# A change to a kernel

A Trainium2 kernel in Tile for eight cores. Each change is traced through the code before it is run; then its result is given, and at the end why.

## The inputs

From the reference program:

~~~python
kernel_name = 'mk_seq_preln_d1_jaxref_r8_c805de'
~~~

The reference program's inputs, by name, type and shape, before any split over the cores:

~~~text
L0_attn_x: bfloat16 [8, 512, 128]
L0_attn_ln0_g: bfloat16 [128]
L0_attn_ln0_b: bfloat16 [128]
L0_attn_ln1_g: bfloat16 [128]
L0_attn_ln1_b: bfloat16 [128]
L0_attn_time_decay: bfloat16 [128]
L0_attn_time_first: bfloat16 [128]
L0_attn_tm_k: bfloat16 [128]
L0_attn_tm_v: bfloat16 [128]
L0_attn_tm_r: bfloat16 [128]
L0_attn_Wk: bfloat16 [128, 128]
L0_attn_Wv: bfloat16 [128, 128]
L0_attn_Wr: bfloat16 [128, 128]
L0_attn_Wo: bfloat16 [128, 128]
L0_attn_cm_k: bfloat16 [128]
L0_attn_cm_r: bfloat16 [128]
L0_attn_Wck: bfloat16 [128, 512]
L0_attn_Wcv: bfloat16 [512, 128]
L0_attn_Wcr: bfloat16 [128, 128]
L0_ffn_ln1_g: bfloat16 [128]
L0_ffn_ln1_b: bfloat16 [128]
L0_ffn_ln2_g: bfloat16 [128]
L0_ffn_ln2_b: bfloat16 [128]
L0_ffn_Wq: bfloat16 [128, 128]
L0_ffn_Wk: bfloat16 [128, 128]
L0_ffn_Wv: bfloat16 [128, 128]
L0_ffn_Wo: bfloat16 [128, 128]
L0_ffn_Wg: bfloat16 [128, 8]
L0_ffn_W1: bfloat16 [8, 128, 512]
L0_ffn_b1: bfloat16 [8, 512]
L0_ffn_W2: bfloat16 [8, 512, 128]
L0_ffn_b2: bfloat16 [8, 128]
~~~

## The kernel

This version passes the check below.

~~~python
import concourse.bass as bass
import concourse.tile as tile
from concourse import mybir
from concourse.masks import make_identity
from concourse.libnrt import PhysicalAddress, get_dma_mask_from_physical, logical_to_physical_core_id
F32 = mybir.dt.float32
BF = mybir.dt.bfloat16
HF = mybir.dt.float16
ACT = mybir.ActivationFunctionType
ALU = mybir.AluOpType
T, C, FF, E, H = 512, 128, 512, 8, 16
EPS = 1e-5
SHIFT = 40.0
ZLO, ZHI = 1e-25, 1e30
def input_shard_spec():
    return {"L0_attn_x": (("core_a", "core_b", "hbm"), None, None)}
def kernel(tc, ins, outs):
    nc = tc.nc
    V, S, G, P = nc.vector, nc.scalar, nc.gpsimd, nc.tensor
    A = lambda n: ins["L0_attn_" + n]
    Fn = lambda n: ins["L0_ffn_" + n]
    out = outs[0]
    with tc.sbuf_pool(name="w", bufs=1) as wp, tc.sbuf_pool(name="a", bufs=1) as ap:
        def wt(shape, dt=BF, name=None):
            return wp.tile(shape, dt, name=name)
        def at(shape, dt=BF, name=None):
            return ap.tile(shape, dt, name=name)
        xtok = at([128, 4, 128], BF, "xtok")
        names = [("a", "ln0_g"), ("a", "ln0_b"), ("a", "tm_k"), ("a", "tm_v"), ("a", "tm_r"),
                 ("a", "time_decay"), ("a", "time_first")]
        names2 = [("a", "ln1_g"), ("a", "ln1_b"), ("a", "cm_k"), ("a", "cm_r"),
                  ("f", "ln1_g"), ("f", "ln1_b"), ("f", "ln2_g"), ("f", "ln2_b")]
        NV, NV2 = len(names), len(names2)
        vrow = wt([NV, 128], BF, "vrow")
        vrow2 = wt([NV2, 128], BF, "vrow2")
        src = {sn: (A(sn[1]) if sn[0] == "a" else Fn(sn[1])) for sn in names + names2}
        nc.sync.dma_start(out=xtok[:].rearrange("p (f k) c -> p f k c", f=2), in_=A("x")[0].rearrange("(f p k) c -> p f k c", f=2, k=2))
        for i in range(NV):
            nc.sync.dma_start(out=vrow[i:i + 1, :], in_=src[names[i]][:].unsqueeze(0))
        S.preload_act_table_set("natural_log_exp_and_others")
        def load(name, src, shape, eng):
            t = wt(shape, BF, name)
            eng.dma_start(out=t[:], in_=src)
            return t
        wk = load("wk", A("Wk")[:], [128, 128], G)
        ident = wt([128, 128], BF, "ident")
        make_identity(nc, ident[:])
        wr = load("wr", A("Wr")[:], [128, 128], nc.sync)
        wv = load("wv", A("Wv")[:], [128, 128], nc.sync)
        wo = load("wo", A("Wo")[:], [128, 128], G)
        for i in range(NV2):
            (nc.sync if i % 2 else G).dma_start(out=vrow2[i:i + 1, :], in_=src[names2[i]][:].unsqueeze(0))
        wck = load("wck", A("Wck")[:], [128, 512], nc.sync)
        wcr = load("wcr", A("Wcr")[:], [128, 128], G)
        wcv = load("wcv", A("Wcv")[:].rearrange("(c p) d -> p c d", p=128), [128, 4, 128], nc.sync)
        fq = load("fq", Fn("Wq")[:], [128, 128], nc.sync)
        fk = load("fk", Fn("Wk")[:], [128, 128], nc.sync)
        fv = load("fv", Fn("Wv")[:], [128, 128], nc.sync)
        fo = load("fo", Fn("Wo")[:], [128, 128], nc.sync)
        fg = load("fg", Fn("Wg")[:], [128, 8], nc.sync)
        b2 = load("b2", Fn("b2")[:], [8, 128], nc.sync)
        b1r = load("b1r", Fn("b1")[:].rearrange("e (c p) -> (e c) p", p=128), [32, 128], nc.sync)
        w1 = load("w1", Fn("W1")[:].rearrange("e d f -> d e f"), [128, 8, 512], nc.sync)
        w2 = load("w2", Fn("W2")[:].rearrange("e (c p) d -> p e c d", p=128), [128, 8, 4, 128], nc.sync)
        identh = wt([128, 128], HF, "identh")
        cm = wt([128, 128], BF, "cm")
        jm = wt([128, 128], BF, "jm")
        G.memset(jm[:], 1.0 / 128)
        eps1 = wt([128, 1], F32, "eps1")
        V.memset(eps1[:], EPS)
        eps2 = wt([128, 1], F32, "eps2")
        V.memset(eps2[:], EPS * EPS)
        c30 = wt([128, 1], F32, "c30")
        V.memset(c30[:], 30.0)
        every = at([128, 8, 512], BF, "every")
        vec = wt([128, 8], F32, "vec")
        vec2 = wt([128, 8], F32, "vec2")
        hm = wt([128, 4], F32, "hm")
        b1t = wt([128, 32], F32, "b1t")
        ctxT = at([128, 512], HF, "ctxT")
        xmT = at([128, 512], HF, "xmT")
        qT = at([128, 512], HF, "qT")
        kf = at([128, 512], HF, "kf")
        km = at([128, 4, 512], HF, "km")
        vaug = at([128, 4, 16, 9], HF, "vaug")
        ET = mybir.EngineType
        with tc.psum_pool(name="pm", bufs=8) as pm:
            def ps(shape=(128, 512), dt=F32):
                return pm.tile(list(shape), dt, name="ps")
            man = tc.manual_schedule(engines={ET.Activation, ET.DVE, ET.Pool, ET.PE})
            man.__enter__()
            st0 = at([128, 4, 6], F32, "st0")
            mv0 = at([128, 4, 2], F32, "mv0")
            for n in range(4):
                V.bn_stats(out=st0[:, n, :], in_=xtok[:, n, :])
            for n in range(4):
                V.bn_aggr(out=mv0[:, n, :], in_=st0[:, n, :])
            lr0 = at([128, 2, 4], F32, "lr0")
            r0 = at([128, 2, 4], F32, "r0")
            S.activation(out=lr0[:, 0, :], in_=mv0[:, :, 1], func=ACT.Ln, bias=eps2[:], scale=1.0 + EPS)
            S.activation(out=lr0[:, 1, :], in_=mv0[:, :, 1], func=ACT.Ln, bias=eps1[:], scale=1.0)
            S.activation(out=r0[:], in_=lr0[:], func=ACT.Exp, scale=-0.5)
            V.tensor_copy(out=identh[:], in_=ident[:])
            col = {sn: vec[:, i:i + 1] for i, sn in enumerate(names)}
            col.update({sn: vec2[:, i:i + 1] for i, sn in enumerate(names2)})
            xbt = at([128, 4, 128], HF, "xbt")
            for n in range(4):
                V.tensor_scalar(out=xbt[:, n, :], in0=xtok[:, n, :], scalar1=mv0[:, n, 0:1],
                                scalar2=r0[:, 0, n:n + 1], op0=ALU.subtract, op1=ALU.mult)
            pv = ps((128, 8), BF)
            P.transpose(pv[:, :NV], vrow[:], ident[:NV, :NV])
            V.tensor_copy(out=vec[:, :NV], in_=pv[:, :NV])
            dw = wt([128, 1], F32, "dw")
            S.activation(out=dw[:], in_=col[("a", "time_decay")], func=ACT.Exp)
            V.tensor_scalar(out=dw[:], in0=dw[:], scalar1=-1.0, scalar2=None, op0=ALU.mult)
            def mixw(w, t, n, tag, eng, eng2=None):
                wa = wt([128, n], HF, "wa" + tag)
                wb = wt([128, n], HF, "wb" + tag)
                if eng is S:
                    S.activation(out=wa[:], in_=w[:], func=ACT.Copy, scale=t)
                else:
                    eng.tensor_scalar(out=wa[:], in0=w[:], scalar1=t, scalar2=None, op0=ALU.mult)
                (eng2 or eng).tensor_tensor(out=wb[:], in0=w[:], in1=wa[:], op=ALU.subtract)
                return wa, wb
            wka, wkb = mixw(wk, col[("a", "tm_k")], 128, "k", V)
            wra, wrb = mixw(wr, col[("a", "tm_r")], 128, "r", S, G)
            wva, wvb = mixw(wv, col[("a", "tm_v")], 128, "v", S, G)
            xlt = at([128, 4, 128], HF, "xlt")
            xa = at([128, 514], HF, "xa")
            G.memset(xa[:, 0:2], 0.0)
            for f in range(2):
                px = ps((128, 2, 128), HF)
                for k in range(2):
                    n = 2 * f + k
                    P.transpose(px[:, k, :], xbt[:, n, :], identh[:])
                V.tensor_scalar(out=xa[:, 2 + 256 * f:258 + 256 * f].rearrange("c (p k) -> c k p", k=2), in0=px[:],
                                scalar1=col[("a", "ln0_g")], scalar2=col[("a", "ln0_b")], op0=ALU.mult, op1=ALU.add)
            pv2 = ps((128, 8), BF)
            P.transpose(pv2[:], vrow2[:], ident[:NV2, :NV2])
            V.tensor_copy(out=vec2[:], in_=pv2[:])
            def hv(t, f, o=0):
                return t[:, o + 256 * f:o + 256 * f + 256]
            def mix2(wa, wb, x, f, pt):
                P.matmul(pt, lhsT=wa, rhs=hv(x, f, 2), start=True, stop=False)
                P.matmul(pt, lhsT=wb, rhs=hv(x, f, 1), start=False, stop=True)
            pp = at([128, 512], F32, "pp")
            ar = at([128, 4, 512], HF, "ar")
            gg = at([128, 512], F32, "gg")
            G.memset(ar[:, 0, 0:1], 0.0)
            G.memset(gg[:, 0:1], 0.0)
            ku = at([128, 512], F32, "ku")
            e1 = at([128, 512], F32, "e1")
            e2 = at([128, 512], HF, "e2")
            ff = at([128, 2, 512], HF, "ff")
            vb = at([128, 512], HF, "vb")
            sr = at([128, 512], F32, "sr")
            srh = at([128, 512], HF, "srh")
            ab = at([128, 2, 514], HF, "ab")
            G.memset(ab[:, :, 0:2], 0.0)
            ev = at([128, 512], HF, "ev")
            fv2 = at([128, 512], HF, "fv2")
            den = at([128, 512], HF, "den")
            ld = at([128, 512], F32, "ld")
            rd = at([128, 512], HF, "rd")
            num = at([128, 512], HF, "num")
            rwkv = at([128, 512], HF, "rwkv")
            kp, vp, rp = [None] * 2, [None] * 2, [None] * 2
            HH = range(2)
            for f in HH:
                for lst, a_, b_ in ((kp, wka, wkb), (rp, wra, wrb), (vp, wva, wvb)):
                    lst[f] = ps((128, 256))
                    mix2(a_[:], b_[:], xa, f, lst[f][:])
            FS = [slice(0, 256), slice(256, 512)]
            LO, HI = (1, 256), (256, 512)
            def d_scan(f):
                V.tensor_tensor_scan(out=hv(pp, f), data0=dw[:].broadcast_to([128, 256]), data1=kp[f][:],
                                     initial=-1e38 if f == 0 else pp[:, 255:256], op0=ALU.add, op1=ALU.max)
            def d_ar(f):
                lo, hi = LO[f], HI[f]
                V.scalar_tensor_tensor(out=ar[:, 0, lo:hi], in0=pp[:, lo - 1:hi - 1], scalar=dw[:], in1=pp[:, lo:hi],
                                       op0=ALU.add, op1=ALU.subtract)
                V.tensor_tensor(out=hv(ar[:, 1, :], f), in0=kp[f][:], in1=hv(pp, f), op=ALU.subtract)
            def a_ku(f):
                S.activation(out=hv(ku, f), in_=kp[f][:], func=ACT.Identity, bias=col[("a", "time_first")])
            def p_gg(f):
                lo, hi = LO[f], HI[f]
                G.tensor_tensor(out=gg[:, lo:hi], in0=ku[:, lo:hi], in1=pp[:, lo - 1:hi - 1], op=ALU.subtract)
            def a_sig(f):
                S.activation(out=hv(sr, f), in_=rp[f][:], func=ACT.Relu, bias=c30[:])
                S.activation(out=hv(sr, f), in_=hv(sr, f), func=ACT.Exp, scale=-1.0, bias=c30[:])
            def a_sig2(f):
                S.activation(out=hv(sr, f), in_=hv(sr, f), func=ACT.Ln, bias=1.0)
                S.activation(out=hv(srh, f), in_=hv(sr, f), func=ACT.Exp, scale=-1.0)
            def a_e(f):
                S.activation(out=hv(e1, f), in_=hv(ar[:, 0, :], f), func=ACT.Exp)
                S.activation(out=hv(e2, f), in_=hv(ar[:, 1, :], f), func=ACT.Exp)
            def a_vb(f):
                S.activation(out=hv(vb, f), in_=vp[f][:], func=ACT.Copy)
            def d_bb(f):
                V.tensor_tensor_scan(out=hv(ab[:, 1, :], f, 2), data0=hv(e1, f), data1=hv(e2, f),
                                     initial=0.0 if f == 0 else ab[:, 1, 257:258], op0=ALU.mult, op1=ALU.add)
            def d_aa(f):
                V.tensor_tensor(out=hv(ev, f), in0=hv(e2, f), in1=hv(vb, f), op=ALU.mult)
                V.tensor_tensor_scan(out=hv(ab[:, 0, :], f, 2), data0=hv(e1, f), data1=hv(ev, f),
                                     initial=0.0 if f == 0 else ab[:, 0, 257:258], op0=ALU.mult, op1=ALU.add)
            def d_g(f):
                V.tensor_scalar(out=hv(ar[:, 2, :], f), in0=hv(gg, f), scalar1=-1.0, scalar2=0.0, op0=ALU.mult, op1=ALU.min)
                V.tensor_scalar(out=hv(ar[:, 3, :], f), in0=hv(gg, f), scalar1=0.0, scalar2=None, op0=ALU.min)
            def a_ff(f):
                S.activation(out=ff[:, :, FS[f]], in_=ar[:, 2:4, FS[f]], func=ACT.Exp)
            def p_fv(f):
                G.tensor_tensor(out=hv(fv2, f), in0=ff[:, 1, FS[f]], in1=hv(vb, f), op=ALU.mult)
            def d_den(f):
                V.tensor_tensor(out=hv(den, f), in0=ff[:, 0, FS[f]], in1=hv(ab[:, 1, :], f, 1), op=ALU.mult)
                V.tensor_tensor(out=hv(den, f), in0=hv(den, f), in1=ff[:, 1, FS[f]], op=ALU.add)
            def a_rd(f):
                S.activation(out=hv(ld, f), in_=hv(den, f), func=ACT.Ln)
                S.activation(out=hv(rd, f), in_=hv(ld, f), func=ACT.Exp, scale=-1.0)
            def d_num(f):
                V.tensor_tensor(out=hv(num, f), in0=ff[:, 0, FS[f]], in1=hv(ab[:, 0, :], f, 1), op=ALU.mult)
                V.tensor_tensor(out=hv(num, f), in0=hv(num, f), in1=hv(fv2, f), op=ALU.add)
                V.tensor_tensor(out=hv(num, f), in0=hv(num, f), in1=hv(srh, f), op=ALU.mult)
            def d_out(f):
                V.tensor_tensor(out=hv(rwkv, f), in0=hv(num, f), in1=hv(rd, f), op=ALU.mult)
            def p_xlt(n):
                G.tensor_scalar(out=xlt[:, n, :], in0=xtok[:, n, :], scalar1=mv0[:, n, 0:1],
                                scalar2=r0[:, 1, n:n + 1], op0=ALU.subtract, op1=ALU.mult)
            wm = ps((128, 2, 256))
            def warm(rhs, n):
                for _ in range(n // 2):
                    P.matmul(wm[:], lhsT=identh[:], rhs=rhs.unsqueeze(1).broadcast_to([128, 2, 256]), start=True, stop=True)
                for _ in range(n % 2):
                    P.matmul(wm[:, 0, :], lhsT=identh[:], rhs=rhs, start=True, stop=True)
            wom = wt([128, 1], F32, "wom")
            V.tensor_reduce(out=wom[:], in_=wo[:], axis=mybir.AxisListType.X, op=ALU.add)
            V.tensor_scalar(out=wom[:], in0=wom[:], scalar1=-1.0 / 128, scalar2=None, op0=ALU.mult)
            woc = wt([128, 128], HF, "woc")
            V.tensor_scalar(out=woc[:], in0=wo[:], scalar1=wom[:], scalar2=None, op0=ALU.add)
            a_ku(0)
            d_scan(0)
            a_sig(0)
            a_sig2(0)
            d_ar(0)
            warm(hv(ar[:, 1, :], 0), 5)
            a_e(0)
            warm(hv(e2, 0), 5)
            p_gg(0)
            p_xlt(0)
            p_xlt(1)
            d_scan(1)
            a_vb(0)
            a_ku(1)
            d_bb(0)
            d_ar(1)
            a_e(1)
            a_sig(1)
            warm(hv(e2, 1), 6)
            p_gg(1)
            p_xlt(2)
            p_xlt(3)
            d_aa(0)
            d_g(0)
            a_ff(0)
            warm(ff[:, 0, 0:256], 6)
            a_vb(1)
            wcra, wcrb = mixw(wcr, col[("a", "cm_r")], 128, "cr", S, G)
            p_fv(0)
            wcka, wckb = mixw(wck, col[("a", "cm_k")], 512, "ck", S, G)
            d_bb(1)
            d_den(0)
            warm(hv(den, 0), 6)
            a_rd(0)
            d_aa(1)
            d_g(1)
            a_ff(1)
            a_sig2(1)
            warm(ff[:, 0, 256:512], 5)
            d_num(0)
            warm(hv(num, 0), 1)
            p_fv(1)
            sq = at([128, 512], BF, "sq")
            lv = at([128, 512], F32, "lv")
            rs = at([128, 2, 512], F32, "rs")
            xh = at([128, 512], HF, "xh")
            xcm = at([128, 514], HF, "xcm")
            G.memset(xcm[:, 0:2], 0.0)
            s2 = at([128, 512], F32, "s2")
            sg = at([128, 512], HF, "sg")
            kk = at([128, 4, 512], HF, "kk")
            rk = at([128, 512], F32, "rk")
            hT = at([128, 512], HF, "hT")
            G.memset(vaug[:], 1.0)
            def rstd(var, f, i, scale, epst):
                S.activation(out=hv(lv, f), in_=var[:], func=ACT.Ln, bias=epst[:], scale=scale)
                S.activation(out=hv(rs[:, i, :], f), in_=hv(lv, f), func=ACT.Exp, scale=-0.5)
            tv = lambda t, k: t[:].rearrange("c (p k) -> c k p", k=2)[:, k, :]
            x1c, xx1, var1, kv = ([None] * 2 for _ in range(4))
            def lb1(f):
                x1c[f] = ps((128, 256))
                P.matmul(x1c[f][:], lhsT=woc[:], rhs=hv(rwkv, f), start=True, stop=False)
                for k in range(2):
                    P.matmul(tv(x1c[f], k), lhsT=xlt[:, 2 * f + k, :], rhs=identh[:], start=False, stop=(k == 1))
            def lb2a(f):
                S.activation(out=hv(sq, f), in_=x1c[f][:], func=ACT.Square)
            def lb2b(f):
                var1[f] = ps((128, 256))
                P.matmul(var1[f][:], lhsT=jm[:], rhs=hv(sq, f), start=True, stop=True)
            def lb3(f):
                V.tensor_tensor(out=hv(xh, f), in0=x1c[f][:], in1=hv(rs[:, 0, :], f), op=ALU.mult)
                V.tensor_scalar(out=hv(xcm, f, 2), in0=hv(xh, f), scalar1=col[("a", "ln1_g")],
                                scalar2=col[("a", "ln1_b")], op0=ALU.mult, op1=ALU.add)
            d_out(0)
            lb1(0)
            lb2a(0)
            warm(hv(num, 0), 4)
            lb2b(0)
            d_den(1)
            warm(hv(den, 1), 6)
            S.activation(out=hv(ld, 1), in_=hv(den, 1), func=ACT.Ln)
            S.activation(out=hv(lv, 0), in_=var1[0][:], func=ACT.Ln, bias=eps1[:], scale=1.0)
            S.activation(out=hv(rd, 1), in_=hv(ld, 1), func=ACT.Exp, scale=-1.0)
            S.activation(out=hv(rs[:, 0, :], 0), in_=hv(lv, 0), func=ACT.Exp, scale=-0.5)
            d_num(1)
            warm(hv(num, 1), 1)
            V.tensor_reduce(out=hm[:], in_=ident[:].rearrange("p (g j d) -> p j g d", g=4, j=4),
                            axis=mybir.AxisListType.XY, op=ALU.add)
            d_out(1)
            lb3(0)
            V.tensor_tensor(out=cm[:], in0=ident[:], in1=jm[:], op=ALU.subtract)
            lb1(1)
            man.__exit__(None, None, None)
            man = tc.manual_schedule(engines={ET.Activation, ET.DVE, ET.PE})
            man.__enter__()
            def xx(f):
                xx1[f] = ps((128, 256))
                P.matmul(xx1[f][:], lhsT=wo[:], rhs=hv(rwkv, f), start=True, stop=False)
                for k in range(2):
                    P.matmul(tv(xx1[f], k), lhsT=xlt[:, 2 * f + k, :], rhs=identh[:], start=False, stop=False)
                    P.matmul(tv(xx1[f], k), lhsT=xtok[:, 2 * f + k, :], rhs=ident[:], start=False, stop=(k == 1))
            pb = ps((128, 32), BF)
            P.transpose(pb[:], b1r[:], ident[:32, :32])
            rrp, kc = [None] * 2, {}
            def rr(f):
                rrp[f] = ps((128, 256))
                mix2(wcra[:], wcrb[:], xcm, f, rrp[f][:])
                kv[f] = ps((128, 256))
            def sgm(f):
                s2f = hv(s2, f)
                S.activation(out=s2f, in_=rrp[f][:], func=ACT.Relu, bias=c30[:])
                yield
                S.activation(out=s2f, in_=s2f, func=ACT.Exp, scale=-1.0, bias=c30[:])
                yield
                S.activation(out=s2f, in_=s2f, func=ACT.Ln, bias=1.0)
                yield
                S.activation(out=hv(sg, f), in_=s2f, func=ACT.Exp, scale=-1.0)
                yield
            def kcm(f, c):
                kc[f, c] = ps((128, 256))
                mix2(wcka[:, c * 128:(c + 1) * 128], wckb[:, c * 128:(c + 1) * 128], xcm, f, kc[f, c][:])
            def rl(f, c, sq_=True):
                kkv = hv(kk[:, c, :], f)
                if c in (0, 3):
                    V.tensor_scalar(out=kkv, in0=kc.pop((f, c))[:], scalar1=0.0, scalar2=None, op0=ALU.max)
                else:
                    S.activation(out=kkv, in_=kc.pop((f, c))[:], func=ACT.Relu)
                if sq_:
                    sqr(f, c)
            def sqr(f, c):
                kkv = hv(kk[:, c, :], f)
                V.tensor_tensor(out=kkv, in0=kkv, in1=kkv, op=ALU.mult)
            def kvm(f, c):
                P.matmul(kv[f][:], lhsT=wcv[:, c, :], rhs=hv(kk[:, c, :], f), start=(c == 0), stop=(c == 3))
            def c0a(f):
                V.tensor_tensor(out=hv(rk, f), in0=kv[f][:], in1=hv(sg, f), op=ALU.mult)
            def c0(f):
                V.tensor_tensor(out=hv(xmT, f), in0=hv(rk, f), in1=xx1[f][:], op=ALU.add)
            def c1(f, ps):
                xc2 = ps((128, 256))
                P.matmul(xc2[:], lhsT=cm[:], rhs=hv(xmT, f), start=True, stop=True)
                yield
                S.activation(out=hv(sq, f), in_=xc2[:], func=ACT.Square)
                var = ps((128, 256))
                P.matmul(var[:], lhsT=jm[:], rhs=hv(sq, f), start=True, stop=True)
                yield
                rstd(var, f, 0, 1.0 + EPS, eps2)
                V.tensor_tensor(out=hv(xh, f), in0=xc2[:], in1=hv(rs[:, 0, :], f), op=ALU.mult)
                V.tensor_scalar(out=hv(hT, f), in0=hv(xh, f), scalar1=col[("f", "ln1_g")],
                                scalar2=col[("f", "ln1_b")], op0=ALU.mult, op1=ALU.add)
                yield
            rr(0)
            kcm(0, 0)
            lb2a(1)
            kcm(0, 1)
            g0, g1, q0 = sgm(0), sgm(1), c1(0, ps)
            next(g0)
            lb2b(1)
            rl(0, 0)
            kcm(0, 2)
            kcm(0, 3)
            rl(0, 1)
            rstd(var1[1], 1, 0, 1.0, eps1)
            kvm(0, 0)
            lb3(1)
            next(g0)
            rl(0, 2)
            kvm(0, 1)
            rl(0, 3)
            next(g0)
            xx(0)
            rr(1)
            kcm(1, 0)
            kcm(1, 1)
            kvm(0, 2)
            next(g0)
            kvm(0, 3)
            next(g1)
            rl(1, 0, False)
            kcm(1, 2)
            kcm(1, 3)
            rl(1, 1, False)
            c0a(0)
            sqr(1, 0)
            c0(0)
            sqr(1, 1)
            next(g1)
            next(q0)
            rl(1, 2)
            kvm(1, 0)
            kvm(1, 1)
            next(q0)
            next(g1)
            rl(1, 3)
            kvm(1, 2)
            xx(1)
            kvm(1, 3)
            next(g1)
            c0a(1)
            c0(1)
            next(q0)
            V.tensor_copy(out=b1t[:], in_=pb[:])
            man.__exit__(None, None, None)
        zz = wt([1, 512], BF, "zz")
        G.memset(zz[:], 0.0)
        ones = wt([128, 1], BF, "ones")
        G.memset(ones[:], 1.0)
        I32 = mybir.dt.int32
        def tk(t, f, k):
            return t[:, 256 * f:256 * f + 256].rearrange("c (p k) -> c k p", k=2)[:, k, :]
        rz = at([128, 4, 16], F32, "rz")
        ctok = at([128, 4, 128], HF, "ctok")
        st2 = at([128, 4, 6], F32, "st2")
        mv2 = at([128, 4, 2], F32, "mv2")
        r2 = at([128, 4, 1], F32, "r2")
        ve = at([128, 4, 1], F32, "ve")
        mh = wt([128, 4, 1], F32, "mh")
        G.memset(mh[:], -0.5)
        xh2 = at([128, 4, 128], HF, "xh2")
        mT = at([128, 512], HF, "mT")
        top = at([128, 4, 8], F32, "top")
        ts = at([128, 4], F32, "ts")
        lgs = at([128, 4, 8], F32, "lgs")
        dl = at([128, 4, 8], F32, "dl")
        mk = at([128, 4, 8], F32, "mk")
        gate = at([128, 4, 8], F32, "gate")
        gateb = at([128, 4, 8], HF, "gateb")
        gT = at([8, 4, 128], HF, "gT")
        acc = at([128, 4, 128], F32, "acc")
        yo = at([128, 512], BF, "yo")
        ok = at([128, 2, 32], F32, "ok")
        okc = at([128, 1], F32, "okc")
        okb = at([128, 1], BF, "okb")
        rzi = at([128, 2, 32], F32, "rzi")
        flag = at([1, 1], mybir.dt.int32, "flag")
        hm16 = wt([128, 16], F32, "hm16")
        st1 = at([128, 4, 6], F32, "st1")
        mv1 = at([128, 4, 2], F32, "mv1")
        r1 = at([128, 4, 1], F32, "r1")
        ve1 = at([128, 4, 1], F32, "ve1")
        xl2t = at([128, 4, 128], HF, "xl2t")
        manual = {ET.Activation, ET.PE, ET.DVE, ET.Pool}
        with tc.psum_pool(name="psc", bufs=2) as psc, tc.sbuf_pool(name="et", bufs=6) as ep, \
                tc.sbuf_pool(name="hh", bufs=20) as hp:
            man = tc.manual_schedule(engines=manual)
            man.__enter__()
            def att_s(f, j, gp, kp_):
                sp = psc.tile([128, 2, 512], F32, name="sc")
                for gi in range(2):
                    g = 2 * gp + gi
                    for i in range(2):
                        kt = 2 * kp_ + i
                        P.matmul(sp[:, gi, 256 * i:256 * i + 256],
                                 lhsT=km[32 * g:32 * g + 32, j, kt * 128:(kt + 1) * 128],
                                 rhs=qT[32 * g:32 * g + 32, 256 * f:256 * f + 256], start=True, stop=True,
                                 tile_position=(32 * g, 0))
                et = ep.tile([128, 2, 512], BF, name="et")
                S.activation(out=et[:], in_=sp[:], func=ACT.Exp, scale=8.0 ** -0.5, bias=-SHIFT)
                return et
            def att_v(et, f, j, gp, kp_):
                for gi in range(2):
                    h = 4 * (2 * gp + gi) + j
                    for i in range(2):
                        ev_ = et[:, gi, 256 * i:256 * i + 256].rearrange("p (q k) -> p k q", k=2)
                        kt = 2 * kp_ + i
                        for k in range(2):
                            P.matmul(ctx[f][:, k, h, :], lhsT=ev_[:, k, :], rhs=vaug[:, kt, h, :],
                                     start=False, stop=(kt == 3), skip_group_check=True)
            def post(f, cx, tanh):
                ns = slice(2 * f, 2 * f + 2)
                x2 = ph((128, 2, 128))
                P.matmul(x2[:], lhsT=identh[:], rhs=xl2t[:, ns, :], start=True, stop=False, skip_group_check=True)
                V.reciprocal(out=rz[:, ns, :], in_=cx[:, :, :, 8])
                V.tensor_tensor(out=ctok[:, ns, :].rearrange("p a (h d) -> p (a h) d", d=8),
                                in0=cx[:, :, :, 0:8].rearrange("p a h d -> p (a h) d"),
                                in1=rz[:, ns, :].rearrange("p a h -> p (a h)").unsqueeze(2).broadcast_to([128, 32, 8]),
                                op=ALU.mult)
                V.tensor_copy(out=rzi[:, f, :].rearrange("p (a h) -> p a h", a=2), in_=cx[:, :, :, 8])
                yield
                pct = ph((128, 256), HF)
                for k in range(2):
                    P.transpose(pct[:, k * 128:(k + 1) * 128], ctok[:, 2 * f + k, :], identh[:])
                V.tensor_copy(out=ctxT[:, 256 * f:256 * f + 256], in_=pct[:])
                yield
                for k in range(2):
                    P.matmul(x2[:, k, :], lhsT=ctxT[:, 256 * f + 128 * k:256 * f + 128 * k + 128], rhs=fo[:],
                             start=False, stop=True, skip_group_check=True)
                for k in range(2):
                    V.bn_stats(out=st2[:, 2 * f + k, :], in_=x2[:, k, :])
                for k in range(2):
                    V.bn_aggr(out=mv2[:, 2 * f + k, :], in_=st2[:, 2 * f + k, :])
                V.tensor_scalar(out=ve[:, ns, :], in0=mv2[:, ns, 1:2], scalar1=EPS, scalar2=None, op0=ALU.add)
                G.tensor_tensor(out=r2[:, ns, :], in0=ve[:, ns, :], in1=mh[:, ns, :], op=ALU.pow)
                yield
                for k in range(2):
                    n = 2 * f + k
                    V.tensor_scalar(out=xh2[:, n, :], in0=x2[:, k, :], scalar1=mv2[:, n, 0:1], scalar2=r2[:, n, :],
                                    op0=ALU.subtract, op1=ALU.mult)
                yield
                pm2 = ph((128, 2, 128), HF)
                for k in range(2):
                    n = 2 * f + k
                    P.transpose(pm2[:, k, :], xh2[:, n, :], identh[:])
                V.tensor_scalar(out=mT[:, 256 * f:256 * f + 256], in0=pm2[:].rearrange("c k p -> c (k p)"),
                                scalar1=col[("f", "ln2_g")], scalar2=col[("f", "ln2_b")], op0=ALU.mult, op1=ALU.add)
                yield
                lg = ph((128, 2, 8))
                for k in range(2):
                    n = 2 * f + k
                    P.matmul(lg[:, k, :], lhsT=mT[:, n * 128:n * 128 + 128], rhs=fg[:], start=True, stop=True)
                V.tensor_copy(out=lgs[:, ns, :], in_=lg[:])
                for k in range(2):
                    V.max(out=top[:, 2 * f + k, :], in_=lgs[:, 2 * f + k, :])
                V.tensor_tensor(out=ts[:, ns], in0=top[:, ns, 0], in1=top[:, ns, 1], op=ALU.add)
                V.scalar_tensor_tensor(out=dl[:, ns, :], in0=lgs[:, ns, :], scalar=-2.0,
                                       in1=ts[:, ns].unsqueeze(2).broadcast_to([128, 2, 8]), op0=ALU.mult, op1=ALU.add)
                V.tensor_tensor(out=mk[:, ns, :], in0=lgs[:, ns, :],
                                in1=top[:, ns, 1].unsqueeze(2).broadcast_to([128, 2, 8]), op=ALU.is_ge)
                yield
                if tanh:
                    S.activation(out=dl[:, ns, :], in_=dl[:, ns, :], func=ACT.Tanh, scale=-0.5)
                    V.tensor_scalar(out=dl[:, ns, :], in0=dl[:, ns, :], scalar1=0.5, scalar2=0.5, op0=ALU.mult, op1=ALU.add)
                else:
                    V.tensor_scalar(out=dl[:, ns, :], in0=dl[:, ns, :], scalar1=30.0, scalar2=None, op0=ALU.min)
                    S.activation(out=dl[:, ns, :], in_=dl[:, ns, :], func=ACT.Exp)
                    V.tensor_scalar(out=dl[:, ns, :], in0=dl[:, ns, :], scalar1=1.0, scalar2=None, op0=ALU.add)
                    V.reciprocal(out=dl[:, ns, :], in_=dl[:, ns, :])
                V.tensor_tensor(out=gate[:, ns, :], in0=dl[:, ns, :], in1=mk[:, ns, :], op=ALU.mult)
                V.tensor_copy(out=gateb[:, ns, :], in_=gate[:, ns, :])
                yield
                pg = ph((8, 2, 128), HF)
                for k in range(2):
                    P.transpose(pg[:, k, :], gateb[:, 2 * f + k, :], identh[:])
                V.tensor_copy(out=gT[:, ns, :], in_=pg[:])
                yield
                pr = ph((128, 2, 128))
                for k in range(2):
                    P.matmul(pr[:, k, :], lhsT=identh[:], rhs=xl2t[:, 2 * f + k, :], start=True, stop=False)
                    P.matmul(pr[:, k, :], lhsT=ctxT[:, 256 * f + 128 * k:256 * f + 128 * k + 128], rhs=fo[:],
                             start=False, stop=False)
                    P.matmul(pr[:, k, :], lhsT=tk(xmT, f, k), rhs=identh[:], start=False, stop=False)
                    P.matmul(pr[:, k, :], lhsT=gT[:, 2 * f + k, :], rhs=b2[:], start=False, stop=True)
                V.tensor_copy(out=acc[:, ns, :], in_=pr[:])
            def okz():
                for f in range(2):
                    zv = rzi[:, f, :]
                    V.tensor_scalar(out=ok[:, f, :], in0=zv, scalar1=ZLO, scalar2=None, op0=ALU.is_ge)
                    V.scalar_tensor_tensor(out=ok[:, f, :], in0=zv, scalar=ZHI, in1=ok[:, f, :],
                                           op0=ALU.is_le, op1=ALU.mult)
                V.tensor_reduce(out=okc[:], in_=ok[:].rearrange("p f z -> p (f z)"), axis=mybir.AxisListType.X, op=ALU.add)
                V.tensor_copy(out=okb[:], in_=okc[:])
            def okm(ph):
                pf = ph((128, 32))
                P.matmul(pf[0:1, 0:1], lhsT=okb[:], rhs=ones[:], start=True, stop=True)
                V.tensor_copy(out=flag[:], in_=pf[0:1, 0:1])
            def fallback(ph, pcx, psc, post, held):
                V.tensor_reduce(out=hm16[:], in_=ident[:].rearrange("p (h d) -> p h d", d=8), axis=mybir.AxisListType.X,
                                op=ALU.add)
                ctxF = at([128, 4, 16, 9], F32, "ctxF")
                qm = at([128, 512], HF, "qm")
                nm = at([128, 4], F32, "nm")
                ee = at([128, 512], HF, "ee")
                eT = at([128, 4, 128], HF, "eT")
                with tc.For_i(0, 16, 1) as h:
                    V.tensor_scalar(out=qm[:], in0=qT[:], scalar1=hm16[:, bass.ds(h, 1)], scalar2=None, op0=ALU.mult)
                    for n in range(4):
                        s_ = psc.tile([128, 2, 512], F32, name="sc")
                        P.matmul(s_[:, 0, :], lhsT=tk(qm, n // 2, n % 2), rhs=kf[:], start=True, stop=True)
                        V.tensor_reduce(out=nm[:, n:n + 1], in_=s_[:, 0, :], axis=mybir.AxisListType.X, op=ALU.max)
                        V.tensor_scalar(out=nm[:, n:n + 1], in0=nm[:, n:n + 1], scalar1=-(8.0 ** -0.5), scalar2=None,
                                        op0=ALU.mult)
                        S.activation(out=ee[:], in_=s_[:, 0, :], func=ACT.Exp, scale=8.0 ** -0.5, bias=nm[:, n:n + 1])
                        pT = ph((128, 4, 128), HF)
                        for kt in range(4):
                            P.transpose(pT[:, kt, :], ee[:, kt * 128:kt * 128 + 128], identh[:])
                        V.tensor_copy(out=eT[:], in_=pT[:])
                        cx = pcx.tile([128, 512], F32, name="ctx")
                        for kt in range(4):
                            P.matmul(cx[:, 0:9], lhsT=eT[:, kt, :],
                                     rhs=vaug[:, kt, bass.ds(h, 1), :].rearrange("p a d -> p (a d)"),
                                     start=(kt == 0), stop=(kt == 3))
                        V.tensor_copy(out=ctxF[:, n, bass.ds(h, 1), :].rearrange("p a d -> p (a d)"), in_=cx[:, 0:9])
                for _ in post(0, ctxF[:, 0:2], False):
                    pass
                for _ in post(1, ctxF[:, 2:4], True):
                    pass
                hF = at([128, 4, 512], BF, "hF")
                gF = at([128, 4, 8], F32, "gF")
                V.tensor_copy(out=gF[:], in_=gate[:])
                V.memset(gF[:, 2:4, 6:8], 0.0)
                with tc.For_i(0, 8, 1) as e:
                    for c in range(4):
                        s_ = psc.tile([128, 2, 512], F32, name="sc")
                        P.matmul(s_[:, 0, :], lhsT=w1[:, bass.ds(e, 1), c * 128:(c + 1) * 128].rearrange("p a c -> p (a c)"),
                                 rhs=mT[:], start=True, stop=True)
                        S.activation(out=hF[:, c, :], in_=s_[:, 0, :], func=ACT.Gelu_apprx_tanh,
                                     bias=b1t[:, bass.ds(e * 4 + c, 1)])
                    for m in range(4):
                        cx = pcx.tile([128, 512], F32, name="ctx")
                        for c in range(4):
                            P.matmul(cx[:, 0:128], lhsT=hF[:, c, m * 128:m * 128 + 128],
                                     rhs=w2[:, bass.ds(e, 1), c, :].rearrange("p a d -> p (a d)"),
                                     start=(c == 0), stop=(c == 3))
                        V.scalar_tensor_tensor(out=acc[:, m, :], in0=cx[:, 0:128], scalar=gF[:, m, bass.ds(e, 1)],
                                               in1=acc[:, m, :], op0=ALU.mult, op1=ALU.add)
                V.tensor_copy(out=yo[:, 0:256], in_=acc[:, 0:2, :].rearrange("p n c -> p (n c)"))
                for e, hs in held:
                    for c in range(4):
                        s_ = psc.tile([128, 2, 512], F32, name="sc")
                        P.matmul(s_[:, 0, 0:256], lhsT=w1[:, e, c * 128:(c + 1) * 128], rhs=mT[:, 256:512],
                                 start=True, stop=True)
                        S.activation(out=hs[c][:, 0:256], in_=s_[:, 0, 0:256], func=ACT.Gelu_apprx_tanh,
                                     bias=b1t[:, e * 4 + c:e * 4 + c + 1])
            def resid(f):
                ns = slice(2 * f, 2 * f + 2)
                pt = ph((128, 2, 128))
                for k in range(2):
                    P.matmul(pt[:, k, :], lhsT=tk(xmT, f, k), rhs=identh[:], start=True, stop=True)
                for k in range(2):
                    V.bn_stats(out=st1[:, 2 * f + k, :], in_=pt[:, k, :])
                for k in range(2):
                    V.bn_aggr(out=mv1[:, 2 * f + k, :], in_=st1[:, 2 * f + k, :])
                V.tensor_scalar(out=ve1[:, ns, :], in0=mv1[:, ns, 1:2], scalar1=EPS, scalar2=None, op0=ALU.add)
                G.tensor_tensor(out=r1[:, ns, :], in0=ve1[:, ns, :], in1=mh[:, ns, :], op=ALU.pow)
                for k in range(2):
                    n = 2 * f + k
                    V.tensor_scalar(out=xl2t[:, n, :], in0=pt[:, k, :], scalar1=mv1[:, n, 0:1], scalar2=r1[:, n, :],
                                    op0=ALU.subtract, op1=ALU.mult)
            def c2(f, ps):
                kp2, qp = ps((128, 256)), ps((128, 256))
                P.matmul(kp2[:], lhsT=fk[:], rhs=hv(hT, f), start=True, stop=True)
                P.matmul(qp[:], lhsT=fq[:], rhs=hv(hT, f), start=True, stop=True)
                S.activation(out=hv(kf, f), in_=kp2[:], func=ACT.Copy)
                V.tensor_copy(out=hv(qT, f), in_=qp[:])
                for j in range(4):
                    V.tensor_scalar(out=hv(km[:, j, :], f), in0=hv(kf, f), scalar1=hm[:, j:j + 1], scalar2=None,
                                    op0=ALU.mult)
            def c3(f, ps):
                vp2 = ps((128, 2, 128))
                for k in range(2):
                    n = 2 * f + k
                    P.matmul(vp2[:, k, :], lhsT=hT[:, n * 128:(n + 1) * 128], rhs=fv[:], start=True, stop=True)
                V.tensor_copy(out=vaug[:, 2 * f:2 * f + 2, :, 0:8], in_=vp2[:].rearrange("p n (h d) -> p n h d", d=8))
            heads = [(j, gp) for j in range(4) for gp in range(2)]
            steps = ([(0, j, gp, kq) for kq in range(2) for j, gp in heads] +
                     [(1, j, gp, kq) for j, gp in heads for kq in range(2)])
            ets = {}
            with tc.psum_pool(name="pm2", bufs=4) as pm2_:
                def ps2(shape, dt=F32):
                    return pm2_.tile(list(shape), dt, name="ps2")
                qt = psc.tile([128, 2, 512], F32, name="sc")
                qts = [qt[:, 0, 0:256], qt[:, 1, 0:256]]
                q1 = c1(1, lambda shape: qts.pop(0))
                next(q1)
                c2(0, ps2)
                next(q1)
                next(q1)
                ets[0] = att_s(*steps[0])
                ets[1] = att_s(*steps[1])
                c3(0, ps2)
                c2(1, ps2)
                ets[2] = att_s(*steps[2])
                ets[3] = att_s(*steps[3])
            with tc.psum_pool(name="pcx", bufs=2) as pcx, tc.psum_pool(name="pps", bufs=2) as pps:
                def ph(shape, dt=F32):
                    return pps.tile(list(shape), dt, name="ph")
                ctx = []
                for f in range(2):
                    c = pcx.tile([128, 512], F32, name="ctx")
                    P.matmul(c[:, 0:288], lhsT=zz[:, 0:128], rhs=zz[:, 0:288], start=True, stop=False, skip_group_check=True)
                    ctx.append(c[:, 0:288].rearrange("p (a h d) -> p a h d", a=2, h=16))
                p0 = None
                for i, st_ in enumerate(steps):
                    if i >= 4:
                        ets[i] = att_s(*st_)
                    if i == 4:
                        for z in (0, 1, 2):
                            att_v(ets.pop(z), *steps[z])
                    if i >= 5:
                        att_v(ets.pop(i - 2), *steps[i - 2])
                    if i == 4:
                        c3(1, ph)
                    if i == 6:
                        resid(0)
                    if i == 9:
                        resid(1)
                    if i == 10:
                        pw = ph((128, 512))
                        def warm2(n):
                            for _ in range(n):
                                P.matmul(pw[:], lhsT=identh[:], rhs=qT[:], start=True, stop=True)
                    if i == 17:
                        p0 = post(0, ctx[0], False)
                        next(p0)
                    if i in (19, 21, 23, 24, 25, 27, 29):
                        next(p0, None)
                def w1_pair(e, c0, lo, w, hts, alt=False, dry=0):
                    if alt:
                        h1 = pcx.tile([128, 512], F32, name="ctx")[:].rearrange("p (a b) -> p a b", a=2)
                    else:
                        h1 = psc.tile([128, 2, 512], F32, name="sc")
                    for _ in range(dry):
                        P.matmul(h1[:, 0, 0:w], lhsT=identh[:], rhs=qT[:, 0:w], start=True, stop=True)
                    for c in (c0, c0 + 1):
                        P.matmul(h1[:, c - c0, 0:w], lhsT=w1[:, e, c * 128:(c + 1) * 128], rhs=mT[:, lo:lo + w],
                                 start=True, stop=True)
                    for c in (c0, c0 + 1):
                        ht = hp.tile([128, 512], BF, name="ht")
                        S.activation(out=ht[:, 0:w], in_=h1[:, c - c0, 0:w], func=ACT.Gelu_apprx_tanh,
                                     bias=b1t[:, e * 4 + c:e * 4 + c + 1])
                        hts.append(ht)
                def w2_jobs(e, fs, hts, last):
                    jobs = []
                    for f in fs:
                        def job(split=False, f=f):
                            yp = pcx.tile([128, 512], F32, name="ctx")[:, 0:256].rearrange("p (n c) -> p n c", n=2)
                            o = 256 * (f - fs[0])
                            for n in range(2):
                                for c in range(4):
                                    P.matmul(yp[:, n, :], lhsT=hts[c][:, o + n * 128:o + n * 128 + 128],
                                             rhs=w2[:, e, c, :], start=(c == 0), stop=(c == 3))
                            def fin():
                                for n in range(2):
                                    m = 2 * f + n
                                    dst = yo[:, m * 128:(m + 1) * 128] if f in last else acc[:, m, :]
                                    V.scalar_tensor_tensor(out=dst, in0=yp[:, n, :], scalar=gate[:, m, e:e + 1],
                                                           in1=acc[:, m, :], op0=ALU.mult, op1=ALU.add)
                            if split:
                                return fin
                            fin()
                        jobs.append(job)
                    return jobs
                p1 = post(1, ctx[1], True)
                h5, h6, h7, h0 = [], [], [], []
                h1_ = []
                att_v(ets.pop(30), *steps[30])
                w1_pair(5, 0, 0, 256, h5)
                att_v(ets.pop(31), *steps[31])
                next(p1)
                w1_pair(5, 2, 0, 256, h5)
                w1_pair(6, 0, 0, 256, h6, True)
                next(p1)
                next(p1)
                w1_pair(6, 2, 0, 256, h6)
                next(p0, None)
                w1_pair(7, 0, 0, 256, h7)
                fin5 = w2_jobs(5, [0], h5, [])[0](True)
                next(p1)
                w1_pair(7, 2, 0, 256, h7, False, 3)
                next(p1)
                fin5()
                w1_pair(0, 0, 0, 512, h0, False, 2)
                next(p1)
                w2_jobs(6, [0], h6, [])[0]()
                next(p1)
                w1_pair(0, 2, 0, 512, h0)
                w1_pair(1, 0, 0, 512, h1_)
                w2_jobs(7, [0], h7, [])[0]()
                next(p1)
                w1_pair(1, 2, 0, 512, h1_)
                next(p1, None)
                jobs = w2_jobs(0, [0, 1], h0, [])
                jobs.pop(0)()
                jobs += w2_jobs(1, [0, 1], h1_, [])
                seq = [(e, [0, 1], [0] if e == 4 else []) for e in range(2, 5)] + [(e, [1], []) for e in (5, 6, 7)]
                held = []
                for e, fs, last in seq:
                    hts = []
                    for c in (0, 2):
                        w1_pair(e, c, 256 * fs[0], 256 * len(fs), hts)
                        for jb in jobs[:1 if len(jobs) < 4 else 2]:
                            jb()
                        jobs = jobs[1 if len(jobs) < 4 else 2:]
                    if e == 2:
                        okz()
                    if e == 3:
                        okm(ph)
                    if len(fs) == 1:
                        while len(jobs) > 1:
                            jobs.pop(0)()
                    if e > 5 and len(fs) == 1:
                        held.append((e, hts))
                    else:
                        jobs += w2_jobs(e, fs, hts, last)
                for jb in jobs:
                    jb()
                rv = nc.values_load(flag[0:1, 0:1], min_val=0, max_val=8192)
                man.__exit__(None, None, None)
                with tc.If(rv < 8192):
                    fallback(ph, pcx, psc, post, held)
                with tc.manual_schedule(engines=manual):
                    for e, hts in held:
                        w2_jobs(e, [1], hts, [1] if e == 7 else [])[0]()
        with tc.collective(replica_groups=[list(range(8))], shared_outs=[every[:]], sems=2) as cc:
            for f in range(2):
                fs = slice(256 * f, 256 * f + 256)
                ov = out[:].rearrange("r (f p k) c -> f p r (k c)", f=2, k=2)[f]
                for arm in tc.SwitchCoreId([mybir.EngineType.Pool, mybir.EngineType.SP]):
                    rank = arm.logical % 8
                    base = arm.logical - rank
                    phys = [logical_to_physical_core_id(base + r, arm.node_id_4) for r in range(8)]
                    if rank:
                        pa = PhysicalAddress.from_phys(phys[0], node_id=arm.node_id_4)
                        cc.remote_dma(every[:, rank, fs], yo[:, fs], remote_sem=cc.sems[f], pid=pa.pnc,
                                      routing_id=pa.rid,
                                      dma_engine_mask=get_dma_mask_from_physical(phys[rank], phys[0]))
                    else:
                        if f == 0:
                            cc.wait_entry_barrier(synchronizes=[every[:]])
                        n = sum(bin(get_dma_mask_from_physical(p, phys[0])).count("1") for p in phys[1:])
                        cc.wait_inc(cc.sems[f], n, acquire=[every[:, :, fs]])
                        nc.sync.dma_start(out=ov[:, 0, :], in_=yo[:, fs])
                        nc.sync.dma_start(out=ov[:, 1:8, :], in_=every[:, 1:8, fs])
~~~

## The check

Each version is built for the chip and then run in the instruction-level simulator with its race detector on. The run must end, and the outputs must be finite and agree with the reference within bounds. A version can fail by a data race, a semaphore race, a deadlock, NaN or inf, wrong values, a read of memory that it has not written, or a refusal by the build. The simulator fills memory that was never written with NaN and refuses most reads of bytes that still belong to an earlier tile. Tile gives a tile its slot at its first write; tiles of one tag take their slots in the order in which the code first writes them, while other ready work may be reordered; a deadlock over slots is found when the kernel is built.

## Change 1, to the kernel above

~~~diff
--- before.py
+++ after.py
@@ -591,7 +591,7 @@
                 pf = ph((128, 32))
                 P.matmul(pf[0:1, 0:1], lhsT=okb[:], rhs=ones[:], start=True, stop=True)
                 V.tensor_copy(out=flag[:], in_=pf[0:1, 0:1])
-            def fallback(ph, pcx, psc, post, held):
+            def fallback(ph, psc, post, held, mm6):
                 V.tensor_reduce(out=hm16[:], in_=ident[:].rearrange("p (h d) -> p h d", d=8), axis=mybir.AxisListType.X,
                                 op=ALU.add)
                 ctxF = at([128, 4, 16, 9], F32, "ctxF")
@@ -612,7 +612,7 @@
                         for kt in range(4):
                             P.transpose(pT[:, kt, :], ee[:, kt * 128:kt * 128 + 128], identh[:])
                         V.tensor_copy(out=eT[:], in_=pT[:])
-                        cx = pcx.tile([128, 512], F32, name="ctx")
+                        cx = s_[:, 1, :]
                         for kt in range(4):
                             P.matmul(cx[:, 0:9], lhsT=eT[:, kt, :],
                                      rhs=vaug[:, kt, bass.ds(h, 1), :].rearrange("p a d -> p (a d)"),
@@ -634,7 +634,7 @@
                         S.activation(out=hF[:, c, :], in_=s_[:, 0, :], func=ACT.Gelu_apprx_tanh,
                                      bias=b1t[:, bass.ds(e * 4 + c, 1)])
                     for m in range(4):
-                        cx = pcx.tile([128, 512], F32, name="ctx")
+                        cx = psc.tile([128, 2, 512], F32, name="sc")[:, 1, :]
                         for c in range(4):
                             P.matmul(cx[:, 0:128], lhsT=hF[:, c, m * 128:m * 128 + 128],
                                      rhs=w2[:, bass.ds(e, 1), c, :].rearrange("p a d -> p (a d)"),
@@ -649,6 +649,7 @@
                                  start=True, stop=True)
                         S.activation(out=hs[c][:, 0:256], in_=s_[:, 0, 0:256], func=ACT.Gelu_apprx_tanh,
                                      bias=b1t[:, e * 4 + c:e * 4 + c + 1])
+                mm6()
             def resid(f):
                 ns = slice(2 * f, 2 * f + 2)
                 pt = ph((128, 2, 128))
@@ -822,13 +823,22 @@
                         jobs += w2_jobs(e, fs, hts, last)
                 for jb in jobs:
                     jb()
+                yp6 = pcx.tile([128, 512], F32, name="ctx")
+                def mm6():
+                    for n in range(2):
+                        for c in range(4):
+                            P.matmul(yp6[:, n * 128:n * 128 + 128], lhsT=held[0][1][c][:, n * 128:n * 128 + 128],
+                                     rhs=w2[:, 6, c, :], start=(c == 0), stop=(c == 3))
+                mm6()
                 rv = nc.values_load(flag[0:1, 0:1], min_val=0, max_val=8192)
                 man.__exit__(None, None, None)
                 with tc.If(rv < 8192):
-                    fallback(ph, pcx, psc, post, held)
+                    fallback(ph, psc, post, held, mm6)
                 with tc.manual_schedule(engines=manual):
-                    for e, hts in held:
-                        w2_jobs(e, [1], hts, [1] if e == 7 else [])[0]()
+                    for m in (2, 3):
+                        V.scalar_tensor_tensor(out=acc[:, m, :], in0=yp6[:, (m - 2) * 128:(m - 1) * 128],
+                                               scalar=gate[:, m, 6:7], in1=acc[:, m, :], op0=ALU.mult, op1=ALU.add)
+                    w2_jobs(7, [1], held[1][1], [1])[0]()
         with tc.collective(replica_groups=[list(range(8))], shared_outs=[every[:]], sems=2) as cc:
             for f in range(2):
                 fs = slice(256 * f, 256 * f + 256)
~~~

### Trace

1. Hunks in order.
   - `fallback` loses `pcx` and gains `mm6`.
   - In the head loop, `cx` becomes `s_[:, 1, :]`, the second bank of the two-bank tag `sc` tile.
   - In the expert loop, `cx` becomes bank 1 of a fresh `sc` tile.
   - `mm6()` is called at the end of `fallback`.
   - Before `values_load`, `yp6` (tag `ctx`, one bank) is made and `mm6()` fills columns 0:256 for expert 6.
   - After the `If`, two `scalar_tensor_tensor` read `yp6`, then `w2_jobs(7, ...)` runs alone.

2. Names. Are any uses of `pcx` left in `fallback`? Both `pcx.tile` lines there are replaced, and the `held` loop uses `psc.tile`. The call `fallback(ph, psc, post, held, mm6)` matches the new parameter order. `mm6` closes over `yp6`, `held` and `w2`, all bound before the first call.

3. Contents of `held`. `seq` ends with (5,[1]), (6,[1]), (7,[1]), and `if e > 5 and len(fs) == 1` appends 6 and then 7. So `held[0]` is expert 6 with four `ht` tiles and `held[1]` is expert 7. Each was filled by `w1_pair(e, c, 256, 256, hts)`, which writes `ht[:, 0:256]`. `mm6` reads columns 0:128 for n=0 and 128:256 for n=1. In the old job `o = 256 * (f - fs[0])` is 0 for f=1, so the ranges are identical. No unwritten bytes are read.

4. Arithmetic after the `If`. m=2 reads `yp6[:, 0:128]` and m=3 reads `yp6[:, 128:256]`; n=0 is token block 2 and n=1 is block 3, since `m = 2 * f + n`. The gate is `gate[:, m, 6:7]`. Both results go to `acc`. Then `w2_jobs(7, [1], held[1][1], [1])` takes `dst = yo[...]` because f=1 is in `last`, with `acc` as in1. Expert 6 enters before the final write, as formerly.

5. PSUM flags of `yp6`. n=0 runs c=0..3 with start only at c=0. Then n=1, c=0 has `start=True` and clears the bits of the whole bank. Is a partial sum of n=0 lost? The Trainium skill's PSUM page states that only bits are cleared, not data, and the n=0 group has already had its last matmul. Its 128 columns stay. The second call of `mm6` starts with `start=True` and overwrites each half before accumulating, so the fallback does not add onto the first result.

6. Space. `psc` 2 × 2 banks, `pcx` 2 × 1, `pps` 2 × 1 make 8 banks. `yp6` is `[128, 512]` F32, 2048 bytes per partition, one bank, inside the existing tag. No growth.

7. Slots of tag `ctx`. At the final `for jb in jobs: jb()`, each job writes a `yp` and immediately issues `fin()`, which reads it on the vector engine. `yp6` is first written after all of those, so its slot comes free through a `fin` already earlier in the vector order. It stays live over the `If`. The only later `ctx` tile is that of expert 7, which needs the other slot; that slot's last holder was read by an earlier `fin`. Would `fallback` ask for a `ctx` tile while `yp6` holds one? It no longer allocates from `pcx`, so no third tenant exists. No cycle.

8. Head loop, h=0, n=0: PE writes `s_[:, 0, :]`, vector reduces it, scalar exponentiates it into `ee`, PE transposes into `pT`, vector copies `eT`, PE writes `s_[:, 1, 0:9]`, vector copies it to `ctxF`. n=1 takes the second slot. n=2 needs slot 0, free once the n=0 copy to `ctxF` is done. Does that copy depend on n=2? It needs only `eT` of n=0. The tile is alive longer, but the chain points backwards only. n=3 and the trips up to h=15 repeat this. The `cx` matmuls write the second 2 KiB bank, so their `start=(kt == 0)` leaves the scores' bank alone, and the output of 9 columns fits one bank.

9. Expert loop, e=0: four `sc` tiles for c=0..3, each released by its Gelu; then four for m=0..3, each released by the vector accumulate. With two slots, m=0 waits for the Gelu of c=2, and m=2 for the accumulate of m=0. Every m matmul reads `hF` chunks produced before. The middle trip e=4 and the last e=7 are the same. Bank 0 of these m tiles is unwritten, but only `cx[:, 0:128]` in bank 1 is read.

10. Stale hidden values in the fallback path. The `held` loop rewrites `hs[c][:, 0:256]` from the new `mT`, for experts 6 and 7, before `mm6()`. Are the pre-`If` reads of these tiles by `mm6` ordered against the rewrites? Both are accesses of the same `ht` tiles traced by Tile, which places the write-after-read wait; the second `mm6` then waits for the Gelus. Without this second call `yp6` would be stale; `mm6()` closes that. `gF[:, 2:4, 6:8]` is zeroed, so expert 6 is not counted twice for blocks 2 and 3, and the fallback's `post` rebuilds both `acc` and `gate` before the tail reads them.

11. Bank conflict on `yp6`. The writers are PE before and possibly inside the `If`; the reader is the vector engine after it, with a tracked dependency on the same tile. The PSUM page says two engines in one bank and quadrant at once collide. Expert 7's matmuls can overlap the vector read of `yp6`, but go to the other bank, as `yp6` is not yet released. The untaken branch leaves the pre-`If` writer as the dependency. Printed lines do not show Tile's internals for the merge, but `acc` and the `held` tiles of expert 7 have the same before, inside and after pattern.

12. Operands. `yp6` is the only PSUM input of each new vector instruction; `gate`, `acc` are SBUF F32. The matmul pairs BF16 `ht` with BF16 `w2`, 128 columns. All legal.

13. Weighing. No place led to a failure. The riskiest access is `yp6`, held over the `If` and rewritten inside it; it is closed by the absence of any `pcx` allocation in `fallback`, by `mm6()` after the `held` loop, and by `start=(c == 0)`. The version is expected to pass.

Verdict before the run: it passes the check (chance of passing: 88 in 100).

### Result

The version passed the check.

## Why change 1 passed

A near version deadlocked:

~~~text
concourse.bass_interp.DeadlockException: Deadlock detected!
Tile ctx_1583 (needed by I-1559, BassTileLoopBlock from kernel.py::602) is waiting for a slot of tag 'ctx' (without tag= or offset=, a tile's tag is its name) of pool 'pcx' (bufs=2); only 1 of that tag's slots is held (by ctx_1528), but this control-flow block can't start until as many are free as its body uses.
If the tiles on a line above must be live at the same time, raise bufs= for their tag or give some of them another tag.
Core 0, ins I-1641, InstMatmult from kernel.py::510 deadlocked waiting for instruction I-1629, InstMatmult from kernel.py::613 to start in instruction I-1641
[cut]
~~~

From that version to this one:

~~~diff
--- before.py
+++ after.py
@@ -592,5 +592,5 @@
                 P.matmul(pf[0:1, 0:1], lhsT=okb[:], rhs=ones[:], start=True, stop=True)
                 V.tensor_copy(out=flag[:], in_=pf[0:1, 0:1])
-            def fallback(ph, pcx, psc, post, held, mm6):
+            def fallback(ph, psc, post, held, mm6):
                 V.tensor_reduce(out=hm16[:], in_=ident[:].rearrange("p (h d) -> p h d", d=8), axis=mybir.AxisListType.X,
                                 op=ALU.add)
@@ -613,5 +613,5 @@
                             P.transpose(pT[:, kt, :], ee[:, kt * 128:kt * 128 + 128], identh[:])
                         V.tensor_copy(out=eT[:], in_=pT[:])
-                        cx = pcx.tile([128, 512], F32, name="ctx")
+                        cx = s_[:, 1, :]
                         for kt in range(4):
                             P.matmul(cx[:, 0:9], lhsT=eT[:, kt, :],
@@ -635,5 +635,5 @@
                                      bias=b1t[:, bass.ds(e * 4 + c, 1)])
                     for m in range(4):
-                        cx = pcx.tile([128, 512], F32, name="ctx")
+                        cx = psc.tile([128, 2, 512], F32, name="sc")[:, 1, :]
                         for c in range(4):
                             P.matmul(cx[:, 0:128], lhsT=hF[:, c, m * 128:m * 128 + 128],
@@ -834,5 +834,5 @@
                 man.__exit__(None, None, None)
                 with tc.If(rv < 8192):
-                    fallback(ph, pcx, psc, post, held, mm6)
+                    fallback(ph, psc, post, held, mm6)
                 with tc.manual_schedule(engines=manual):
                     for m in (2, 3):
~~~

The likeliest place to break was the PSUM tile `yp6`. It takes one of the two slots of tag `ctx` before `tc.If(rv < 8192)`, and it is still needed after it by `in0=yp6[:, (m - 2) * 128:(m - 1) * 128]`. With `bufs=2`, the code inside the block may therefore use at most one `ctx` slot.

In the near version both loops of `fallback` still wrote `cx = pcx.tile([128, 512], F32, name="ctx")`. Its message names tag `ctx`, pool `pcx`, bufs=2, with one slot held by ctx_1528, most likely `yp6`. It also states the deciding rule: a control-flow block cannot start until as many slots are free as its body uses. Each loop writes four such tiles in turn. One slot was free and the loop block still could not start, so its body uses both. The holder is released only after the `If`, so the wait is circular.

Here the head loop uses `cx = s_[:, 1, :]` and the expert loop uses `psc.tile([128, 2, 512], F32, name="sc")[:, 1, :]`. These place the accumulators in the second bank of `sc` tiles. The earlier `sc` tiles have their last reader before the block, so both `sc` slots can be free. `mm6()` after the `held` loop refreshes `yp6` from the rewritten tiles. Whether the simulator run took that branch is not shown.

On a chip. No chip run of this version is shown, and a pass in the simulator leaves that open.

The trace in hindsight. The forecast was right. Step 7 decided it: it asked whether `fallback` would request a `ctx` tile while `yp6` is live, and closed that with the removed allocations. No conclusion is false, but step 7 speaks of jobs at the final `for jb in jobs: jb()`, and that list is empty by then: the last job, of expert 5, already ran during expert 6's `w1_pair` calls. Its `fin()` still precedes `yp6`, so the slot argument holds. Recounted: 4 + 2 + 2 = 8 banks; `sc` slots alternate, so m=0 waits on c=2 and m=2 on m=0. Step 7 traced slots tile by tile; the message adds that a block waits for all its slots at entry, which steps 8 and 9 did not test for `sc`. Step 11 rested on Tile's unprinted handling of the merge; the pass settles that doubt for the build and for the path simulated, while the fallback's own numbers may be not run.

To carry over. When a change keeps a pool tile live across a Tile `If` or loop whose body does not use that tile, count for its tag the slots that the block's body uses plus the one held: together they must fit in `bufs`, because the block waits for all of its slots before it starts. Check the tag that the body's tiles were moved to in the same way.
